# A change to a kernel

A Trainium2 kernel in raw Bass. Each change is traced through the code before it is run; then its result is given, and at the end why.

## The inputs

From the reference program:

~~~python
kernel_name = 'mk_perceiver_d4_seqx_r4_9edc8f'
~~~

The reference program's inputs, by name, type and shape:

~~~text
x: float32 [64, 32, 256]
ctx_1024: float32 [64, 257, 256]
fside_1x1xSxS2_0: float32 [1, 1, 32, 257]
mask_BxS2_ik0: int32 [64, 257]
mask_Bx1x1xS2_bf1: bool [64, 1, 1, 257]
L0_xattn_Wq_c: float32 [256, 256]
L0_xattn_bq_c: float32 [256]
L0_xattn_Wk_s: float32 [256, 256]
L0_xattn_bk_s: float32 [256]
L0_xattn_Wv_s: float32 [256, 256]
L0_xattn_bv_s: float32 [256]
L0_xattn_Wq_s: float32 [256, 256]
L0_xattn_bq_s: float32 [256]
L0_xattn_Wk_c: float32 [256, 256]
L0_xattn_bk_c: float32 [256]
L0_xattn_Wv_c: float32 [256, 256]
L0_xattn_bv_c: float32 [256]
L0_xattn_Wg: float32 [256, 512]
L0_xattn_bg: float32 [256]
L0_attn_w_q: float32 [256, 256]
L0_attn_w_k: float32 [256, 256]
L0_attn_w_v: float32 [256, 256]
L0_attn_w_o: float32 [256, 256]
L0_attn_b_o: float32 [256]
L0_ffn_ln_scale: float32 [256]
L0_ffn_ln_bias: float32 [256]
L0_ffn_attn_w: float32 [256, 256]
L0_ffn_attn_b: float32 [256]
L0_ffn_gate_w: float32 [8, 256]
L0_ffn_w1: float32 [8, 256, 1024]
L0_ffn_b1: float32 [8, 1024]
L0_ffn_w2: float32 [8, 1024, 256]
L0_ffn_b2: float32 [8, 256]
L0_ffn_next_w: float32 [256, 256]
L0_ffn_next_b: float32 [256]
L1_xattn_Wq: float32 [256, 256]
L1_xattn_bq: float32 [256]
L1_xattn_Wk: float32 [256, 256]
L1_xattn_bk: float32 [256]
L1_xattn_Wv: float32 [256, 256]
L1_xattn_bv: float32 [256]
L1_xattn_Wo: float32 [256, 256]
L1_xattn_bo: float32 [256]
L1_attn_Wq: float32 [512, 256]
L1_attn_bq: float32 [512]
L1_attn_Wk: float32 [512, 256]
L1_attn_bk: float32 [512]
L1_attn_Wv: float32 [512, 256]
L1_attn_bv: float32 [512]
L1_attn_Wo: float32 [256, 512]
L1_attn_bo: float32 [256]
L1_ffn_gamma: float32 [256]
L1_ffn_beta: float32 [256]
L1_ffn_w_q: float32 [2048, 256]
L1_ffn_keys: float32 [8, 64, 2, 128]
L1_ffn_key_in: float32 [4096, 256]
L1_ffn_key_out: float32 [4096, 256]
L2_xattn_Wq: float32 [256, 256]
L2_xattn_bq: float32 [256]
L2_xattn_Wk: float32 [256, 256]
L2_xattn_bk: float32 [256]
L2_xattn_Wv: float32 [256, 256]
L2_xattn_bv: float32 [256]
L2_xattn_Wo: float32 [256, 256]
L2_xattn_bo: float32 [256]
L2_attn_q_w: float32 [256, 256]
L2_attn_q_b: float32 [256]
L2_attn_k_w: float32 [256, 256]
L2_attn_k_b: float32 [256]
L2_attn_v_w: float32 [256, 256]
L2_attn_v_b: float32 [256]
L2_attn_o_w: float32 [256, 256]
L2_attn_o_b: float32 [256]
L2_ffn_router_w: float32 [8, 256]
L2_ffn_experts_bias: float32 [8]
L2_ffn_w1: float32 [8, 256, 512]
L2_ffn_w3: float32 [8, 256, 512]
L2_ffn_w2: float32 [8, 512, 256]
L2_ffn_sw1: float32 [1, 256, 512]
L2_ffn_sw3: float32 [1, 256, 512]
L2_ffn_sw2: float32 [1, 512, 256]
L3_xattn_Wq: float32 [256, 16, 16]
L3_xattn_Wk: float32 [256, 16, 16]
L3_xattn_Wv: float32 [256, 16, 16]
L3_xattn_Wo: float32 [16, 16, 256]
L3_attn_W_kqv: float32 [256, 768]
L3_attn_b_kqv: float32 [768]
L3_attn_W_proj: float32 [256, 256]
L3_attn_b_proj: float32 [256]
L3_attn_slopes: float32 [16]
L3_ffn_router_w: float32 [8, 256]
L3_ffn_router_bias: float32 [8]
L3_ffn_sw1: float32 [256, 512]
L3_ffn_sw3: float32 [256, 512]
L3_ffn_sw2: float32 [512, 256]
L3_ffn_ew1: float32 [8, 256, 256]
L3_ffn_ew2: float32 [8, 256, 256]
~~~

## The kernel

This version passes the check below. Parts that the changes do not touch are left out, as marked.

~~~python
from contextlib import ExitStack
import numpy as np
import concourse.bass as bass
from concourse import mybir
from concourse.alu_op_type import AluOpType as ALU
ACT = mybir.ActivationFunctionType
F32 = mybir.dt.float32
BF16 = mybir.dt.bfloat16
I32 = mybir.dt.int32
U8 = mybir.dt.uint8
U32 = mybir.dt.uint32
X = mybir.AxisListType.X
P = 128
# ... lines 14 to 16 left out
S = 32
KEYS = 257
T = B * S
NT = T // P
BT = P // S
# ... lines 22 to 62 left out
    where, at = {}, 0
# ... lines 64 to 68 left out
class Core:
# ... lines 70 to 79 left out
    def table(self, name, rows=P):
        at, n = self.where[name]
        return self.const[0:rows, at:at + n]
    def rows(self, name, n=P):
# ... lines 84 to 106 left out
def wait(engine, sem, n):
    engine.wait_ge(sem, n)
    engine.nop(nofuse=True)
def layer_norm_root(pool, nc, s, n, mean, rstd, minus_half):
    wait(pool, s["mean_ready"], n)
# ... lines 112 to 114 left out
def after(engine, sem, count, alone=False):
    if isinstance(count, int) and count < 1:
        return
    if alone:
        wait(engine, sem, count)
    else:
        engine.wait_ge(sem, count)
def staged_tiles(engine, turn, count=NT):
# ... lines 123 to 129 left out
def not_first(i):
    return not (isinstance(i, int) and i == 0)
def norm_stats(dve, nc, s, n, x_tile, stats, mean):
    nc.vector.bn_stats(stats, x_tile).then_inc(s["stats_ready"], 1)
    wait(dve, s["stats_ready"], n)
# ... lines 135 to 141 left out
def self_attention(core, tag, rope=False, alibi=False):
    nc = core.nc
    R, HH = 4, 2
# ... lines 145 to 147 left out
    with ExitStack() as ctx:
# ... lines 149 to 157 left out
        wt = {k: pack[k] for k in "qkvo"}
# ... lines 159 to 162 left out
        qT, kT = sb("qT", [P, 2, C, P]), sb("kT", [P, 2, C, P])
# ... lines 164 to 166 left out
        probsT = sb("probsT", [P, R, BT, S])
# ... lines 168 to 178 left out
        ps_s = ps("ps_s", [P, R, 512])
# ... lines 180 to 188 left out
        ident = core.table("ident")
# ... lines 190 to 213 left out
        def _(pool):
            def rotate_keys(n, slot):
# ... lines 216 to 221 left out
                nc.gpsimd.tensor_tensor(kT[:, slot], kraw[:], krot, ALU.add).then_inc(s["kT_ready"], 1)
# ... lines 223 to 234 left out
        def _(pe):
            def scores(n, slot):
# ... lines 237 to 240 left out
                pe.wait_ge(s["kT_ready"], n)
# ... lines 242 to 250 left out
            def turn_rows(i):
# ... lines 252 to 260 left out
                if there(i, -1):
                    after(pe, s["ctxT_ready"], i - 1)
                    rows = mixed[:].rearrange("p r g d -> p (r g d)")
# ... lines 264 to 287 left out
            def values(n, slot):
                after(pe, s["v_spread"], n - 1)
                if rope:
                    after(pe, scores_read, n - 1)
                pe.wait_ge(s["xnT_ready"], n)
                for b in range(BT):
                    for c in range(C):
                        by_head = wt["v"][:, c, :].rearrange("p (a r h d) -> p a h r d", a=C, r=R, h=HH)
                        for g in range(4):
                            at = slice(32 * g, 32 * g + 32)
                            last = nc.tensor.matmul(ps_v[at, b, :], xnT[:, slot, c, S * b:S * b + S],
                                                    by_head[:, g // HH, g % HH], start=(c == 0), stop=(c == C - 1),
                                                    skip_group_check=True, tile_position=(0, 32 * g))
                last.then_inc(s["v_ready"], 1)
            def weighed_values(n, slot):
                after(pe, s["ctx_normed"], n - 1)
                pe.wait_ge(s["v_spread"], n)
                wait(pe, s["probs_turned"], n)
# ... lines 306 to 337 left out
        def _(act):
# ... lines 339 to 344 left out
            def keep_context(i):
                act.wait_ge(s["turned"], i + XA + 1)
                after(act, s["y_ready"], i - 1)
                kept(ctxT[:], ps_t[:, 1], "bv").then_inc(s["ctxT_ready"], 1)
            def keep_rows(i, par):
                if there(i, XA):
                    act.wait_ge(s["turned"], i + XA + 1)
                    after(act, s["v_ready"], i + XA - 1)
                    nc.scalar.copy(xnT[:, (par + XA) % 2], ps_t[:, 0]).then_inc(s["xnT_ready"], 1)
            def keep_queries_and_keys(n, slot):
# ... lines 355 to 360 left out
                else:
                    after(act, s["scores_ready"], n - 2)
                    kept(kT[:, slot], ps_qk[:, 1], "bk").then_inc(s["kT_ready"], 1)
            def keep_rotated(n):
# ... lines 365 to 367 left out
                nc.scalar.copy(rot[:], ps_qkr[:]).then_inc(s["rot_ready"], 1)
# ... lines 369 to 484 left out
def cross_attention(core, tag, mask=None, mask_type=None):
    nc = core.nc
    K2 = KEYS - 1
    R, HH = 4, 2
    with ExitStack() as ctx:
# ... lines 490 to 496 left out
        per_batch = {k: [nc.alloc_semaphore(f"{tag}_{k}{b}") for b in range(BT)] for k in
                     """ctx_loaded k_ready kT_ready v_ready v_kept scores_ready biased_ready max_ready
                     exp_ready inv_ready share_ready tail_share_ready probs_turned_1 probs_turned_2 probsT_1 probsT_2
                     shares_turned shares_kept o_ready o_weighed oT_kept""".split()}
        pack = core.pack(tag)
        wt, wo = {k: pack[k] for k in "qkv"}, pack["o"]
        cols = {k: pack[k] for k in ("bq", "bk") if k in pack}
        rows = {k: pack[k] for k in ("bv", "bo") if k in pack}
        ctx_tail = pack["ctx_tail"]
        ctx_sb = sb("ctx_sb", [P, BT, C, K2])
# ... lines 507 to 512 left out
        kT = sb("kT", [P, BT, C, KEYS])
        v = sb("v", [P, BT, 2, D])
        scores = sb("scores", [P, BT, R, KEYS])
# ... lines 516 to 521 left out
        probsT = sb("probsT", [P, 2, 2, R, P])
# ... lines 523 to 525 left out
        ps_s = ps("ps_s", [P, R, 512])
        ps_kv = ps("ps_kv", [P, 2, K2])
        ps_p = ps("ps_p", [P, R, P])
        ps_o, ps_x = ps("ps_o", [P, 512]), ps("ps_x", [P, 512])
# ... lines 530 to 535 stand in the diff
        def _(sp):
            context = core.inputs["ctx_T"].rearrange("(c p) (t b k) -> p t b c k", p=P, b=BT, k=KEYS)
            if mask:
# ... lines 539 to 542 left out
            def load_context(i, b):
                sp.dma_start(ctx_sb[:, b], context[:, i, b, :, 0:K2]).then_inc(per_batch["ctx_loaded"][b], 16)
# ... lines 545 to 558 left out
            with sp.Fori(1, NT) as i:
                if mask:
                    wait(sp, s["mask_bias_ready"], i)
                    load_mask(i)
                for b in range(BT):
                    wait(sp, per_batch["k_ready"][b], i)
                    wait(sp, per_batch["v_ready"][b], i)
# ... lines 566 to 576 left out
        def _(pool):
# ... lines 578 to 581 left out
            def mask_bias(n):
                if mask:
                    after(pool, per_batch["biased_ready"][BT - 1], n - 1)
                    wait(pool, s["mask_loaded"], n * 16)
                    nc.gpsimd.tensor_scalar(bias[:], mask_raw[:], 0.0, MASKED, ALU.is_equal, ALU.mult).then_inc(
                        s["mask_bias_ready"], 1)
            def shares(i, at, before2):
                b, n = at
                if before2:
                    pool.wait_ge(per_batch["o_ready"][before2[0]], before2[1])
# ... lines 592 to 599 left out
            def turn(i, first, last):
                n = i + 1
                for t in range(BT):
                    ahead, before = (batch(t + k, n, first, last) for k in (1, -1))
                    if t == 0:
                        if "bo" in rows:
                            after(pool, s["x_done"], n - 1)
                            nc.gpsimd.tensor_tensor(x_plus_bo[:], core.x[:, i, :], rows["bo"][:], ALU.add).then_inc(
# ... lines 608 to 626 left out
        def _(pe):
            def turn_xn(n):
                after(pe, s["x_done"], n - 2)
                pe.wait_ge(s["xn_ready"], n)
                nc.tensor.transpose(ps_q[:, 0:P], xn[:, 0:P], ident)
                nc.tensor.transpose(ps_q[:, P:D], xn[:, P:D], ident).then_inc(s["xn_turned"], 1)
            def queries(n):
                pe.wait_ge(s["xnT_ready"], n)
                for oc in range(C):
                    for c in range(C):
                        last = nc.tensor.matmul(ps_q[:, oc * P:oc * P + P], wt["q"][:, c, oc * P:oc * P + P],
                                                xnT[:, c, :], start=(c == 0), stop=(c == C - 1))
                last.then_inc(s["q_ready"], 1)
            def tail_projections():
                for oc in range(C):
                    for c in range(C):
                        last = nc.tensor.matmul(ps_kt[:, oc * B:oc * B + B], wt["k"][:, c, oc * P:oc * P + P],
                                                ctx_tail[:, c, :], start=(c == 0), stop=(c == C - 1))
                last.then_inc(s["tail_keys_ready"], 1)
                for c in range(C):
# ... lines 647 to 668 stand in the diff
                b, n = at
                if before:
                    pe.wait_ge(per_batch["biased_ready"][before[0]], before[1])
                pe.wait_ge(s["q_spread"], n)
                pe.wait_ge(s["tail_put"], n)
                pe.wait_ge(per_batch["kT_ready"][b], n)
                for c in range(C):
                    for r in range(R):
                        of_pair = slice(32 * r, 32 * r + 32)
                        last = nc.tensor.matmul(ps_s[64 * c:64 * c + 64, r, 0:KEYS], q_by_half[of_pair, c, b, :, :],
# ... lines 679 to 697 stand in the diff
                if before:
                    pe.wait_ge(per_batch["o_weighed"][before[0]], before[1])
                pe.wait_ge(per_batch["share_ready"][b], n)
                nc.tensor.transpose(ps_share, share[:, b % 2].rearrange("p r d -> p (r d)"), ident).then_inc(
                    per_batch["shares_turned"][b], 1)
            def outputs(at):
# ... lines 704 to 706 left out
                nc.tensor.matmul(ps_out, tail_share[:, b % 2].rearrange("p r d -> p (r d)"), ident, start=True,
                                 stop=False, skip_group_check=True)
                pe.wait_ge(per_batch["v_kept"][b], n)
                pe.wait_ge(per_batch["probsT_2"][b], n)
                for c in range(C):
                    for kc in range(2):
                        for r in range(R):
                            of_pair = slice(32 * r, 32 * r + 32)
                            last = nc.tensor.matmul(
                                ps_out[of_pair, 64 * c:64 * c + 64], v[:, b, kc, c * P + 32 * r:c * P + 32 * r + 32],
                                probsT[:, b % 2, kc, r, 64 * c:64 * c + 64], start=False, stop=(kc == 1),
                                skip_group_check=True, tile_position=(0, 32 * r))
                last.then_inc(per_batch["o_ready"][b], 1)
            def tile_output(n, following):
                pe.wait_ge(per_batch["oT_kept"][BT - 1], n)
                if following is not None:
                    pe.wait_ge(s["qT_ready"], following)
                for c in range(C):
                    last = nc.tensor.matmul(ps_y, oT[:, c, :, :], wo[:, c, :], start=(c == 0), stop=(c == C - 1))
                last.then_inc(s["y_ready"], 1)
            def turn(i, first, last):
# ... lines 728 to 741 stand in the diff
                    if ahead3:
                        values(ahead3)
# ... lines 744 to 757 stand in the diff
            tile_output(NT, None)
        @block.scalar
        def _(act):
            def keep_xnT(n):
                act.wait_ge(s["xn_turned"], n)
                nc.scalar.copy(xnT[:].rearrange("p c n -> p (c n)"), ps_q).then_inc(s["xnT_ready"], 1)
            def keep_q(n):
                act.wait_ge(s["q_ready"], n)
                after(act, s["q_spread"], n - 1)
                for c in range(C):
                    if "bq" in cols:
                        last = nc.scalar.activation(qT[:, c, :], ps_q[:, c * P:c * P + P], ACT.Identity,
                                                    bias=cols["bq"][:, c:c + 1])
                    else:
                        last = nc.scalar.copy(qT[:, c, :], ps_q[:, c * P:c * P + P])
                last.then_inc(s["qT_ready"], 1)
            def keep_tail_keys():
                act.wait_ge(s["tail_keys_ready"], 1)
                for c in range(C):
                    if "bk" in cols:
                        last = nc.scalar.activation(k_tail[:, c, :], ps_kt[:, c * B:c * B + B], ACT.Identity,
                                                    bias=cols["bk"][:, c:c + 1])
# ... lines 780 to 795 stand in the diff
                act.wait_ge(per_batch["max_ready"][b], n)
                for r in pairs:
                    last = nc.scalar.activation(scores[:, b, r, :], scores[:, b, r, :], ACT.Exp,
# ... lines 799 to 801 left out
            def keep_probs(at, before2):
                b, n = at
                act.wait_ge(per_batch["probs_turned_1"][b], n)
                if before2:
                    act.wait_ge(per_batch["o_ready"][before2[0]], before2[1])
                nc.scalar.copy(probsT[:, b % 2, 0], ps_p[:]).then_inc(per_batch["probsT_1"][b], 1)
            def keep_shares(at, before2):
                b, n = at
                act.wait_ge(per_batch["shares_turned"][b], n)
                if before2:
                    act.wait_ge(per_batch["o_weighed"][before2[0]], before2[1])
                nc.scalar.copy(shareT[:, b % 2], ps_share).then_inc(per_batch["shares_kept"][b], 1)
            def turn(i, first, last):
                n = i + 1
                for t in range(BT):
                    now, before2, ahead, ahead3 = (batch(t + k, n, first, last) for k in (0, -2, 1, 3))
                    keep_probs(now, before2)
# ... lines 819 to 822 left out
                    if ahead3:
                        keep_keys(ahead3)
                    if not last and t == 1:
                        keep_xnT(n + 1)
# ... lines 827 to 838 stand in the diff
        def _(dve):
            def tile_stats(i, n):
                norm_stats(dve, nc, s, n, core.x[:, i, :], stats[:], mean[:])
# ... lines 842 to 854 left out
            def keep_tail_values():
                dve.wait_ge(s["tail_values_ready"], 1)
                if "bv" in rows:
                    nc.vector.tensor_tensor(v_tail[:], ps_vt, rows["bv"][0:B], ALU.add).then_inc(s["tail_values"], 1)
                else:
                    nc.vector.tensor_copy(v_tail[:], ps_vt).then_inc(s["tail_values"], 1)
            def maxima(at):
# ... lines 862 to 866 left out
                wait(dve, per_batch["scores_ready"][b], n)
                for r in range(R):
                    last = nc.vector.tensor_tensor_reduce(scores[:, b, r], ps_s[:, r, 0:KEYS],
                                                          bias[:, b] if mask else bias[:], 1.0, MASKED, ALU.add,
                                                          ALU.max, big[:, b, r:r + 1])
                last.then_inc(per_batch["biased_ready"][b], 1)
# ... lines 873 to 894 stand in the diff
                dve.wait_ge(per_batch["exp_ready"][b], n)
                nc.vector.reciprocal(rinv[:, b, :], rsum[:, b, :]).then_inc(per_batch["inv_ready"][b], 1)
            def weigh(at, before):
                b, n = at
                if before:
                    dve.wait_ge(per_batch["oT_kept"][before[0]], before[1])
# ... lines 901 to 909 left out
            def add_output(i, n):
                dve.wait_ge(s["y_ready"], n)
                if "bo" in rows:
# ... lines 913 to 916 left out
            def turn(i, first, last):
                n = i + 1
                for t in range(BT):
                    now, before, before2, ahead, ahead2, ahead3 = (batch(t + k, n, first, last)
                                                                   for k in (0, -1, -2, 1, 2, 3))
                    if not last and t == 0:
                        tile_stats(i + 1, n + 1)
                    if not first and t == 0:
# ... lines 925 to 931 stand in the diff
                        keep_values(ahead3)
                    if ahead:
                        inverse(ahead)
                    weigh(now, before)
                    if not last and t == 0:
                        tile_normed(i + 1, n + 1)
            tile_stats(0, 1)
# ... lines 939 to 947 stand in the diff
            all_tiles(dve, turn)
            add_output(NT - 1, NT)
def complex_attention(core, tag):
# ... lines 951 to 955 left out
    with ExitStack() as ctx:
# ... lines 957 to 965 left out
        bq, bk, bv, bo = (pack["b" + k] for k in "qkvo")
# ... lines 967 to 975 left out
        probs, probsT = sb("probs", [P, S]), sb("probsT", [P, S])
# ... lines 977 to 979 left out
        ps_s, ps_y = ps("ps_s", [P, 512])[:, 0:S], ps("ps_y", [P, 512])[:, 0:D]
# ... lines 981 to 983 left out
        ident = core.table("ident")
# ... lines 985 to 1016 left out
        def _(pe):
# ... lines 1018 to 1041 left out
            def turn_xn(n):
                after(pe, s["xnT_ready"], n - 1)
                pe.wait_ge(s["xn_ready"], n)
                for c in range(C):
                    last = nc.tensor.transpose(ps_t[:, chunk(c)], xn[:, chunk(c)], ident)
                last.then_inc(s["xn_turned"], 1)
# ... lines 1048 to 1059 left out
            def scores(n, slot):
# ... lines 1061 to 1073 left out
            def weighed_rows(n, slot):
                after(pe, s["x_done"], n - 1)
                pe.wait_ge(s["z_kept"], n)
                wait(pe, s["probs_turned"], n)
# ... lines 1078 to 1100 left out
        def _(act):
            def keep_products():
                act.wait_ge(s["m_ready"], 1)
                nc.scalar.copy(m[:], ps_m[:]).then_inc(s["m_kept"], 1)
            def keep_xnT(n, slot):
                after(act, s["scores_ready"], n - 2)
                act.wait_ge(s["xn_turned"], n)
                nc.scalar.copy(xnT[:, slot].rearrange("p c n -> p (c n)"), ps_t).then_inc(s["xnT_ready"], 1)
# ... lines 1109 to 1119 left out
            def keep_z(n, slot):
                after(act, s["y_ready"], n - 2)
                act.wait_ge(s["z_ready"], n)
                nc.scalar.copy(z[:, slot, :], ps_z).then_inc(s["z_kept"], 1)
# ... lines 1124 to 1138 left out
        def _(dve):
            def spread_bv():
                nc.vector.tensor_copy(bv_rows[:], bv.unsqueeze(2).broadcast_to([P, CE, P])).then_inc(s["bv_spread"], 1)
# ... lines 1142 to 1151 left out
            def maxima(n):
                dve.wait_ge(s["scores_ready"], n)
                nc.vector.tensor_reduce(big[:], ps_s, X, ALU.max, negate=True).then_inc(s["max_ready"], 1)
                dve.wait_ge(s["max_ready"], n)
                nc.vector.tensor_scalar(minus_big[:], big[:], float(scale), None, ALU.mult).then_inc(s["bias_ready"], 1)
            def turn_probs(n):
                dve.wait_ge(s["exp_ready"], n)
                after(dve, s["y_ready"], n - 1)
                nc.vector.transpose(probsT[:], probs[:]).then_inc(s["probs_turned"], 1)
# ... lines 1161 to 1189 left out
def gated_cross_attention(core, tag):
    nc = core.nc
    K2 = KEYS - 1
    scale = float(1.0 / np.sqrt(D))
    with ExitStack() as ctx:
# ... lines 1195 to 1204 left out
        wt = core.pack(tag)
        wg = wt["Wg"]
        cols = {k: wt[k] for k in ("bq_c", "bk_c", "bk_s", "bq_s", "bv_s_col")}
        rows = {k: wt[k] for k in ("bv_c", "bv_s", "bg")}
# ... lines 1209 to 1233 left out
        ident, ones = core.table("ident"), core.table("ones")
        block = ctx.enter_context(nc.Block())
        @block.sync
        def _(sp):
# ... lines 1238 to 1251 left out
            def load_rows(i):
                for b in range(BT):
                    sp.dma_start(ctx_rows[:, b], by_row[i, b, 0:K2, :].rearrange("(k p) d -> p k d", p=P)).then_inc(
# ... lines 1255 to 1260 left out
            with sp.Fori(1, NT) as i:
                wait(sp, s["s1_ready"], i)
                load_context(i)
                wait(sp, s["rows_used"], i)
                load_rows(i)
        @block.gpsimd
        def _(pool):
            def last_key(n):
                pool.wait_ge(s["rows_loaded"], n * (16 * (BT + 1)))
                wait(pool, s["inv1_ready"], n)
# ... lines 1271 to 1280 left out
        def _(pe):
# ... lines 1282 to 1290 left out
            def weight_products():
# ... lines 1292 to 1295 left out
                for k, (weight, bias) in enumerate((("Wk_s", "bq_c"), ("Wq_s", "bk_c"), ("Wq_c", "bk_s"),
                                                    ("Wk_c", "bq_s"))):
                    for oc in range(C):
                        product(ps_s1[:, C * k + oc:C * k + oc + 1], lambda h: wt[weight][:, h, chunk(oc)],
# ... lines 1300 to 1303 left out
                for oc in range(C):
                    last = product(ps_x[:, oc * D:oc * D + D], lambda h: wt["Wv_s"][:, h, chunk(oc)],
# ... lines 1306 to 1310 left out
            def turn_xn(n):
                after(pe, s["c2s_kept"], n - 3)
                pe.wait_ge(s["xn_ready"], n)
                for c in range(C):
                    last = nc.tensor.transpose(ps_t[:, chunk(c)], xn[:, chunk(c)], ident)
                last.then_inc(s["xn_turned"], 1)
            def projections(n):
                pe.wait_ge(s["xnT_ready"], n)
                pe.wait_ge(s["products_kept"], 1)
                after(pe, s["g_kept"], n - 1)
                after(pe, s["s2c_kept"], n - 2)
                product(ps_q_bk, lambda c: xnT[:, c, :], lambda c: w_latent[:, c:c + 1])
                product(ps_k_bq, lambda c: w_context[:, c:c + 1], lambda c: xnT[:, c, :])
                for a, m in enumerate((m_context, m_latent)):
                    for oc in range(C):
                        last = product(ps_m[:, chunk(2 * a + oc)], lambda c: m[:, c, chunk(oc)],
                                       lambda c: xnT[:, c, :])
                last.then_inc(s["projected"], 1)
            def scores(n):
                after(pe, s["ip_kept"], n - 1)
                pe.wait_ge(s["ctx_loaded"], n * (32 * C))
                wait(pe, s["g_kept"], n)
# ... lines 1333 to 1336 left out
                for b in range(BT):
                    at = slice(S * b, S * b + S)
                    dst = ps_x[64 * (b % 2):64 * (b % 2) + 64, S * (b // 2):S * (b // 2) + S]
                    for c in range(C):
# ... lines 1341 to 1349 stand in the diff
                    last = product(ps_s1[at, 0:KEYS], lambda c: folded[:, c, at], lambda c: ctxT[:, c, b, :])
                last.then_inc(s["s1_ready"], 1)
            def interpolate(n):
                after(pe, s["z_kept"], n - 2)
                wait(pe, s["probs2_ready"], n)
# ... lines 1355 to 1360 left out
            def turn_probs(n):
                pe.wait_ge(s["exp1_ready"], n)
                after(pe, s["pc_kept"], n - 1)
                for kc in range(2):
                    last = nc.tensor.transpose(ps_probs[:, chunk(kc)], probs1[:, chunk(kc)], ident)
                last.then_inc(s["probs1_turned"], 1)
            def values(n):
                pe.wait_ge(s["terms_kept"], n)
                after(pe, s["s2c_kept"], n - 1)
                product(ps_v[:, 0:D], lambda c: xnT[:, c, :], lambda c: wt["Wv_c_T"][:, c, :]).then_inc(s["v_ready"], 1)
            def context_attention(n, ahead):
                if ahead:
                    pe.wait_ge(s["terms_kept"], n + 1)
                pe.wait_ge(s["v_kept"], n)
                pe.wait_ge(s["ip_kept"], n)
                nc.tensor.matmul(ps_v[:, 0:D], ip[:], v[:], start=True, stop=True).then_inc(s["s2c_ready"], 1)
            def weighed_context(n):
                pe.wait_ge(s["rows_loaded"], n * (16 * (BT + 1)))
                wait(pe, s["probs1T_ready"], n)
# ... lines 1380 to 1386 left out
            def turn_gate_in(n):
                wait(pe, s["pc_kept"], n)
                after(pe, s["gate_in_ready"], n - 1)
                pe.wait_ge(s["s2c_kept"], n)
                for c in range(C):
                    nc.tensor.transpose(ps_gate[:, chunk(C + c)], s2c[:, chunk(c)], ident)
                for c in range(C):
                    last = nc.tensor.transpose(ps_gate[:, chunk(c)], pc[:, chunk(c)], ident)
                last.then_inc(s["gate_in_turned"], 1)
            def latent_attention(n):
                pe.wait_ge(s["gate_in_ready"], n)
                product(ps_c2s, lambda c: gate_in[:, c, :], lambda c: wt["Wv_s_T"][:, c, :]).then_inc(
                    s["c2s_ready"], 1)
            def gate_product(n):
                if not isinstance(n, int) or n < NT:
                    pe.wait_ge(s["ip_kept"], n + 1)
                product(ps_y[:, 0:D], lambda c: gate_in[:, c, :], lambda c: n_gate[:, c, :], stop=False)
                product(ps_y[:, 0:D], lambda c: gate_in[:, C + c, :], lambda c: wg[:, C + c, :], start=False).then_inc(
# ... lines 1405 to 1414 stand in the diff
                    projections(n + 1)
                if now:
                    interpolate(n)
                    turn_probs(n)
                if now and not_first(i):
# ... lines 1420 to 1424 left out
                if ahead:
                    values(n + 1)
# ... lines 1427 to 1433 left out
        def _(act):
# ... lines 1435 to 1437 left out
            def keep_products():
# ... lines 1439 to 1442 left out
                nc.scalar.copy(constants[:], ps_s1[:, 16:18]).then_inc(s["products_kept"], 1)
            def keep_xnT(n):
                act.wait_ge(s["xn_turned"], n)
                nc.scalar.copy(xnT[:].rearrange("p c n -> p (c n)"), ps_t[:, 0:D]).then_inc(s["xnT_ready"], 1)
# ... lines 1447 to 1469 left out
            def keep_probs(n):
                after(act, s["pc_ready"], n - 1)
                act.wait_ge(s["probs1_turned"], n)
                nc.scalar.copy(probs1T[:].rearrange("p k n -> p (k n)"), ps_probs).then_inc(s["probs1T_ready"], 1)
            def keep_gate_in(n):
                after(act, s["z_ready"], n - 1)
                act.wait_ge(s["gate_in_turned"], n)
                nc.scalar.copy(gate_in[:].rearrange("p c n -> p (c n)"), ps_gate[:]).then_inc(s["gate_in_ready"], 1)
            def gate_exps(n):
                act.wait_ge(s["z_kept"], n)
# ... lines 1480 to 1489 stand in the diff
                    latent_exps(n)
                if ahead:
                    keep_projections(n + 1)
                if now:
                    keep_probs(n)
                if now and not_first(i):
# ... lines 1496 to 1501 left out
        def _(dve):
# ... lines 1503 to 1511 left out
            def keep_gate_bias():
                dve.wait_ge(s["gate_bias_ready"], 1)
                nc.vector.tensor_tensor(gate_bias[:], ps_y[:, 0:D], rows["bg"][:], ALU.add).then_inc(s["gate_bias"], 1)
# ... lines 1515 to 1548 left out
            def keep_values(n):
                after(dve, s["s2c_ready"], n - 1)
                dve.wait_ge(s["v_ready"], n)
                nc.vector.tensor_tensor(v[:], ps_v[:, 0:D], rows["bv_c"][:], ALU.add).then_inc(s["v_kept"], 1)
# ... lines 1553 to 1558 left out
            def keep_latent_attention(n):
                after(dve, s["diff_ready"], n - 1)
                dve.wait_ge(s["c2s_ready"], n)
                nc.vector.tensor_tensor(c2s[:], ps_c2s, rows["bv_s"][:], ALU.add).then_inc(s["c2s_kept"], 1)
# ... lines 1563 to 1580 left out
            def turn(i, now, ahead, ahead2):
# ... lines 1582 to 1591 left out
                if now and not_first(i):
# ... lines 1593 to 1597 left out
                if isinstance(i, int) and i == 0:
                    dve.wait_ge(s["x_rest"], 16)
                if ahead2:
# ... lines 1601 to 1611 stand in the diff
            staged_tiles(dve, turn)
            keep_latent_attention(NT)
            keep_gate(NT)
            differences(NT - 1, NT)
            apply_gate(NT - 1, NT)
def fixed_experts_ffn(core, tag):
# ... lines 1618 to 1623 left out
    with ExitStack() as ctx:
# ... lines 1625 to 1650 left out
        ident = core.table("ident")
        block = ctx.enter_context(nc.Block())
        @block.sync
        def _(sp):
# ... lines 1655 to 1657 left out
            with sp.Fori(0, E) as e:
                wait(sp, s["w1_used"], e + 1)
                sp.dma_start(w1[:], w1_by_expert[e]).then_inc(s["w1_loaded"], 16)
                sp.dma_start(b1[:], core.inputs[w + "b1_col"][e]).then_inc(s["w1_loaded"], 16)
                wait(sp, s["w2_used"], e + 1)
# ... lines 1663 to 1740 left out
        def _(act):
            act.sem_inc(s["w1_used"], 1)
            act.sem_inc(s["w2_used"], 1)
# ... lines 1744 to 1754 left out
            def gelus(n):
# ... lines 1756 to 1765 left out
                act.sem_inc(s["w1_used"], 1)
            def keep_expert_output(n):
# ... lines 1768 to 1774 left out
                act.sem_inc(s["w2_used"], 1)
# ... lines 1776 to 1845 left out
def normed_features(core, tag, xnT_all, router=None, prefetch=None):
    nc = core.nc
    E = 8
    with ExitStack() as ctx:
# ... lines 1850 to 1872 left out
        ident = core.table("ident")
        block = ctx.enter_context(nc.Block())
        @block.sync
        def _(sp):
            if router:
                sp.dma_start(rw[:], core.inputs[weights]).then_inc(s["weights_loaded"], 16)
                sp.dma_start(rb[:], core.rows(bias_row)).then_inc(s["weights_loaded"], 16)
# ... lines 1880 to 1882 left out
        def _(pool):
            wait(pool, s["mean_ready"], NT)
# ... lines 1885 to 1889 left out
        def _(pe):
            if router:
                pe.wait_ge(s["weights_loaded"], 32)
            def turn_xn(slot, i):
                pe.wait_ge(s["xn_ready"], i + 1)
                after(pe, s["bank_read"], i - 1)
                for c in range(C):
                    last = nc.tensor.transpose(ps_t[:, slot, c, :], xn[:, slot, c * P:c * P + P], ident)
                last.then_inc(s["xn_turned"], 1)
# ... lines 1899 to 1908 left out
        def _(act):
            def keep_xnT(slot, i):
                act.wait_ge(s["xn_turned"], i + 1)
                if router:
                    after(act, s["logits_ready"], i - 1)
                    nc.scalar.copy(xnT[:, slot], ps_t[:, slot]).then_inc(s["xnT_ready"], 1)
                nc.scalar.copy(xnT_all[:, :, bass.ts(i, P)], ps_t[:, slot]).then_inc(s["bank_read"], 1)
            def keep_logits(slot, i):
                if router:
                    act.wait_ge(s["logits_ready"], i + 1)
                    nc.scalar.copy(logits[:, i, :], ps_r[:, slot]).then_inc(s["logits_kept"], 1)
# ... lines 1920 to 1927 left out
        def _(dve):
# ... lines 1929 to 1933 left out
            wait(dve, s["rstd_ready"], 1)
# ... lines 1935 to 1943 left out
            def step(ins, name):
                ins.then_inc(then[name], 1)
                wait(dve, then[name], 1)
# ... lines 1947 to 1999 left out
class BlockWeights:
# ... lines 2001 to 2008 left out
    def load(self, sp, first):
        for e in range(self.count):
            for k in range(self.ups):
                sp.dma_start(self.up[:, e, k], self.views[k][first + e]).then_inc(self.loaded, 16)
            sp.dma_start(self.down[:, e], self.views[self.ups][first + e]).then_inc(self.loaded, 16)
def sorted_experts_ffn(core, tag, router, routed, shared, trailing, out=None):
# ... lines 2015 to 2017 left out
    RING = 4
# ... lines 2019 to 2027 left out
    with ExitStack() as ctx:
# ... lines 2029 to 2088 left out
        ident = core.table("ident")
# ... lines 2090 to 2101 left out
        def _(sp):
            sp.dma_start(rw[:], core.inputs[weights_name]).then_inc(s["weights_loaded"], 16)
            sp.dma_start(rb[:], core.rows(bias_name)).then_inc(s["weights_loaded"], 16)
# ... lines 2105 to 2132 left out
        def _(pool):
            for g in range(NG):
                wait(pool, s["mean_ready"], GT * (g + 1))
# ... lines 2136 to 2159 left out
        def _(pe):
            def turn_xn(i):
                pe.wait_ge(s["xn_ready"], i + 1)
                after(pe, s["xnT_ready"], i - 1)
                for c in range(C):
                    last = nc.tensor.transpose(ps_x[:, i % 2, c * P:c * P + P], xn_all[:, i, c * P:c * P + P], ident)
                last.then_inc(s["xn_turned"], 1)
# ... lines 2167 to 2177 left out
                nc.tensor.matmul(ps_r[:, at], core.table("earlier"),
                                 chosen_in[:, tiles(g), :].rearrange("p t e -> p (t e)"), start=True, stop=False)
# ... lines 2180 to 2185 left out
            def turn_rows(n):
                which, i = order[n]
                if which == "routed":
                    pe.wait_ge(rows_loaded[i % RING], 16 * (i // RING + 1))
                    rows = xs[:, i % RING, :]
                else:
                    rows = xn_all[:, i, :]
# ... lines 2193 to 2259 left out
        def _(act):
            def keep_xnT(i):
                act.wait_ge(s["xn_turned"], i + 1)
                after(act, s["logits_ready"], i - 1)
                nc.scalar.copy(xsT[:, i % 2].rearrange("p c n -> p (c n)"), ps_x[:, i % 2, 0:D]).then_inc(
                    s["xnT_ready"], 1)
            def keep_logits(i):
                act.wait_ge(s["logits_ready"], i + 1)
                nc.scalar.copy(logits[:, i, :], ps_logits[i % 2][:, 0:E]).then_inc(s["logits_kept"], 1)
# ... lines 2269 to 2272 left out
            def keep_rowsT(n):
# ... lines 2274 to 2276 left out
                nc.scalar.copy(xsT[:, n % 2].rearrange("p c n -> p (c n)"), ps_x[:, n % 2, 0:D]).then_inc(
                    s["xsT_ready"], 1)
            def activate(n):
# ... lines 2280 to 2282 left out
                rows = hidden[:, n % 2, 0:w.hidden]
# ... lines 2284 to 2507 left out
PH = 8
NK = 64
K8 = 8
EN = PH * K8
# ... lines 2512 to 2523 left out
def normed_and_folded(core, tag, xnT_all, folded, norm_scale, norm_bias, key_in, key_out, units_loaded):
# ... lines 2525 to 2528 left out
    with ExitStack() as ctx:
# ... lines 2530 to 2536 left out
        w_q, keys = sb("w_q", [P, 2 * PH, D]), sb("keys", [P, 2 * PH, NK])
# ... lines 2538 to 2544 left out
        ident = core.table("ident")
# ... lines 2546 to 2626 left out
def chosen_units(core, tag, xnT_all, folded, norm_scale, norm_bias, key_in, key_out, units_loaded):
    nc = core.nc
    J = NK // 2
    K = 8
    TC = NK // K
    JS = J // K
    W3 = 3
    with ExitStack() as ctx:
# ... lines 2635 to 2646 left out
        first = sb("first", [P, 2, TC, P], BF16)
# ... lines 2648 to 2664 left out
        ps_p = ps("ps_p", [P, 2, 512])[:, :, 0:TC * J].rearrange("p h (j n) -> p h j n", j=J)
# ... lines 2666 to 2669 left out
        ident = core.table("ident")
# ... lines 2671 to 2712 left out
        def _(pe):
# ... lines 2714 to 2728 left out
            def build_plane(tile, k):
# ... lines 2730 to 2732 left out
                for token in range(TC):
                    for half in range(2):
                        rows = slice(EN * half, EN * half + EN)
# ... lines 2736 to 2966 left out
def packed(d):
    where, used = {}, set()
    for tag, items in PACKS.items():
        at, arrays, where[tag] = 0, [], {}
        for key, kind, name in items:
# ... lines 2972 to 2984 left out
            rows = d[name].shape[0] if kind == "rows" else P
# ... lines 2986 to 3002 left out
        core = Core(nc, inputs, x_sb, const, where, packs)
# ... lines 3004 to 3044 left out
def laid_out(inputs):
    a = {k: np.asarray(v) for k, v in inputs.items()}
    table, where, rows = constant_tables()
# ... lines 3048 to 3127 left out
~~~

## The check

Each version is built for the chip and then run in the instruction-level simulator with its race detector on. The run must end, and the outputs must be finite and agree with the reference within bounds. A version can fail by a data race, a semaphore race, a deadlock, NaN or inf, wrong values, a read of memory that it has not written, or a refusal by the build. The simulator fills memory that was never written with NaN and refuses most reads of bytes that still belong to an earlier tile.

## Change 1, to the kernel above

~~~diff
--- before.py
+++ after.py
@@ -530,6 +530,13 @@
         ps_out, ps_share, ps_kt = ps_o[:, 0:P], ps_o[:, P:2 * P], ps_o[:, 256:256 + C * B]
         ps_q, ps_y = ps_x[:, 0:D], ps_x[:, D:2 * D]
         ps_vt = ps_p[0:B].rearrange("p r k -> p (r k)")[:, 0:D]
+        def halves(bank):
+            return bank.rearrange("p (a k) -> p a k", a=2)
+        first_keys = (halves(ps_s[:, 0]), halves(ps_s[:, 2]), ps_kv[:])
+        first_values = (halves(ps_s[:, 1]), halves(ps_s[:, 3]), halves(ps_p[:].rearrange("p r k -> p (r k)")))
+        ps_p2 = ps_kv[:].rearrange("p a (r k) -> p (a r) k", r=2)
+        def is_draining(t, last):
+            return last and t >= 1
         ident = core.table("ident")
         block = ctx.enter_context(nc.Block())
         @block.sync
@@ -647,22 +654,23 @@
                     last = nc.tensor.matmul(ps_vt, ctx_tail[:, c, :], wt["v"][:, c, :],
                                             start=(c == 0), stop=(c == C - 1))
                 last.then_inc(s["tail_values_ready"], 1)
-            def keys(at, before):
+            def keys(at, before, dst=ps_kv):
                 b, n = at
                 pe.wait_ge(per_batch["ctx_loaded"][b], n * 16)
                 if before:
                     pe.wait_ge(per_batch["v_kept"][before[0]], before[1])
                 for oc in range(C):
                     for c in range(C):
-                        last = nc.tensor.matmul(ps_kv[:, oc, :], wt["k"][:, c, oc * P:oc * P + P],
+                        last = nc.tensor.matmul(dst[:, oc, :], wt["k"][:, c, oc * P:oc * P + P],
                                                 ctx_sb[:, b, c, :], start=(c == 0), stop=(c == C - 1))
                 last.then_inc(per_batch["k_ready"][b], 1)
-            def values(at):
+            def values(at, dst=ps_kv):
                 b, n = at
-                pe.wait_ge(per_batch["kT_ready"][b], n)
+                if dst is ps_kv:
+                    pe.wait_ge(per_batch["kT_ready"][b], n)
                 for kc in range(2):
                     for c in range(C):
-                        last = nc.tensor.matmul(ps_kv[:, kc, :], ctx_sb[:, b, c, kc * P:kc * P + P],
+                        last = nc.tensor.matmul(dst[:, kc, :], ctx_sb[:, b, c, kc * P:kc * P + P],
                                                 wt["v"][:, c, :], start=(c == 0), stop=(c == C - 1))
                 last.then_inc(per_batch["v_ready"][b], 1)
             def score(at, before):
@@ -679,19 +687,23 @@
                                                 kT[of_pair, b, c, :], start=True, stop=True,
                                                 tile_position=(32 * r, 64 * c))
                 last.then_inc(per_batch["scores_ready"][b], 1)
-            def turn_probs_1(at, before):
+            def turn_probs_1(at, before, draining):
                 b, n = at
                 if before:
-                    pe.wait_ge(per_batch["probsT_2"][before[0]], before[1])
+                    pe.wait_ge(per_batch["probsT_1" if draining else "probsT_2"][before[0]], before[1])
                 pe.wait_ge(per_batch["exp_ready"][b], n)
                 for r in range(R):
                     last = nc.tensor.transpose(ps_p[:, r, :], scores[:, b, r, 0:P], ident)
                 last.then_inc(per_batch["probs_turned_1"][b], 1)
-            def turn_probs_2(at):
+            def turn_probs_2(at, before, draining):
                 b, n = at
-                pe.wait_ge(per_batch["probsT_1"][b], n)
+                if draining:
+                    pe.wait_ge(per_batch["v_kept"][BT - 1], n)
+                    pe.wait_ge(per_batch["probsT_2"][before[0]], before[1])
+                else:
+                    pe.wait_ge(per_batch["probsT_1"][b], n)
                 for r in range(R):
-                    last = nc.tensor.transpose(ps_p[:, r, :], scores[:, b, r, P:K2], ident)
+                    last = nc.tensor.transpose((ps_p2 if draining else ps_p)[:, r, :], scores[:, b, r, P:K2], ident)
                 last.then_inc(per_batch["probs_turned_2"][b], 1)
             def turn_shares(at, before):
                 b, n = at
@@ -728,14 +740,16 @@
                 n = i + 1
                 for t in range(BT):
                     now, before, ahead, ahead2, ahead3 = (batch(t + k, n, first, last) for k in (0, -1, 1, 2, 3))
-                    turn_probs_1(now, before)
+                    if first and t == 0:
+                        pe.wait_ge(per_batch["v_kept"][2], 1)
+                    turn_probs_1(now, before, is_draining(t - 1, last))
                     if ahead3:
                         keys(ahead3, ahead2)
                     if not first and t == 0:
                         tile_output(n - 1, n)
                     if not last and t == 1:
                         turn_xn(n + 1)
-                    turn_probs_2(now)
+                    turn_probs_2(now, before, is_draining(t, last))
                     turn_shares(now, before)
                     if ahead2:
                         score(ahead2, ahead)
@@ -744,14 +758,20 @@
                     outputs(now)
                     if not last and t == 1:
                         queries(n + 1)
-            turn_xn(1)
             core.wait_for_pack(pe)
             tail_projections()
+            keys((0, 1), None, first_keys[0])
+            values((0, 1), first_values[0])
+            turn_xn(1)
+            keys((1, 1), None, first_keys[1])
             queries(1)
-            for b in range(3):
-                keys((b, 1), (b - 1, 1) if b else None)
-                values((b, 1))
+            values((1, 1), first_values[1])
+            keys((2, 1), None, first_keys[2])
             pe.wait_ge(s["tail_values"], 1)
+            values((2, 1), first_values[2])
+            for b in range(2):
+                pe.wait_ge(per_batch["kT_ready"][b], 1)
+                pe.wait_ge(per_batch["v_kept"][b], 1)
             score((0, 1), None)
             score((1, 1), (0, 1))
             all_tiles(pe, turn)
@@ -780,16 +800,16 @@
                     else:
                         last = nc.scalar.copy(k_tail[:, c, :], ps_kt[:, c * B:c * B + B])
                 last.then_inc(s["tail_keys"], 1)
-            def keep_keys(at):
+            def keep_keys(at, src=ps_kv):
                 b, n = at
                 act.wait_ge(per_batch["k_ready"][b], n)
                 after(act, per_batch["scores_ready"][b], n - 1)
                 for c in range(C):
                     if "bk" in cols:
-                        last = nc.scalar.activation(kT[:, b, c, 0:K2], ps_kv[:, c, :], ACT.Identity,
+                        last = nc.scalar.activation(kT[:, b, c, 0:K2], src[:, c, :], ACT.Identity,
                                                     bias=cols["bk"][:, c:c + 1])
                     else:
-                        last = nc.scalar.copy(kT[:, b, c, 0:K2], ps_kv[:, c, :])
+                        last = nc.scalar.copy(kT[:, b, c, 0:K2], src[:, c, :])
                 last.then_inc(per_batch["kT_ready"][b], 1)
             def exps(at, pairs):
                 b, n = at
@@ -827,12 +847,13 @@
                     keep_shares(now, before2)
                     if ahead:
                         exps(ahead, range(1, R))
-            keep_xnT(1)
             core.wait_for_pack(act)
             keep_tail_keys()
+            keep_keys((0, 1), first_keys[0])
+            keep_xnT(1)
+            keep_keys((1, 1), first_keys[1])
             keep_q(1)
-            for b in range(3):
-                keep_keys((b, 1))
+            keep_keys((2, 1), first_keys[2])
             exps((0, 1), range(R))
             all_tiles(act, turn)
         @block.vector
@@ -873,22 +894,22 @@
                 dve.wait_ge(per_batch["biased_ready"][b], n)
                 nc.vector.tensor_scalar(minus_big[:, b, :], big[:, b, :], -1.0, None, ALU.mult).then_inc(
                     per_batch["max_ready"][b], 1)
-            def keep_values(at):
+            def keep_values(at, src=ps_kv):
                 b, n = at
                 dve.wait_ge(per_batch["v_ready"][b], n)
                 after(dve, per_batch["o_ready"][b], n - 1)
                 if "bv" in rows:
-                    last = nc.vector.tensor_tensor(v[:, b], ps_kv[:], rows["bv"][:].unsqueeze(1).broadcast_to(
+                    last = nc.vector.tensor_tensor(v[:, b], src[:], rows["bv"][:].unsqueeze(1).broadcast_to(
                         [P, 2, D]), ALU.add)
                 else:
-                    last = nc.vector.tensor_copy(v[:, b], ps_kv[:])
+                    last = nc.vector.tensor_copy(v[:, b], src[:])
                 last.then_inc(per_batch["v_kept"][b], 1)
-            def keep_probs(at, before2):
+            def keep_probs(at, before2, draining):
                 b, n = at
                 dve.wait_ge(per_batch["probs_turned_2"][b], n)
                 if before2:
                     dve.wait_ge(per_batch["o_ready"][before2[0]], before2[1])
-                nc.vector.tensor_copy(probsT[:, b % 2, 1], ps_p[:]).then_inc(per_batch["probsT_2"][b], 1)
+                nc.vector.tensor_copy(probsT[:, b % 2, 1], ps_p2 if draining else ps_p[:]).then_inc(per_batch["probsT_2"][b], 1)
             def inverse(at):
                 b, n = at
                 after(dve, per_batch["share_ready"][b], n - 1)
@@ -925,7 +946,7 @@
                         add_output(i - 1, n - 1)
                     if not last and t == 2:
                         spread_q(n + 1)
-                    keep_probs(now, before2)
+                    keep_probs(now, before2, is_draining(t, last))
                     if ahead2:
                         maxima(ahead2)
                     if ahead3:
@@ -939,9 +960,10 @@
             tile_normed(0, 1)
             core.wait_for_pack(dve)
             keep_tail_values()
+            keep_values((0, 1), first_values[0])
             spread_q(1)
-            for b in range(3):
-                keep_values((b, 1))
+            for b in (1, 2):
+                keep_values((b, 1), first_values[b])
             maxima((0, 1))
             inverse((0, 1))
             maxima((1, 1))
@@ -1341,9 +1363,6 @@
                         last = nc.tensor.matmul(dst, ctx_sel[:, c, SEL * b:SEL * b + SEL], g[:, c, at], start=False,
                                                 stop=(c == C - 1), skip_group_check=True)
                 last.then_inc(s["s2_ready"], 1)
-                if not (isinstance(n, int) and n == 1):
-                    wait(pe, s["pc_kept"], n - 1)
-                    pe.sem_inc(s["rows_used"], 1)
                 after(pe, s["exp1_ready"], n - 1)
                 for b in range(BT):
                     at = slice(S * b, S * b + S)
@@ -1405,10 +1424,13 @@
                     s["z_ready"], 1)
             def turn(i, now, ahead, ahead2):
                 n = i + 1
+                if ahead:
+                    turn_xn(n + 1)
+                if now and not_first(i):
+                    wait(pe, s["pc_kept"], n - 1)
+                    pe.sem_inc(s["rows_used"], 1)
                 if now:
                     scores(n)
-                if ahead:
-                    turn_xn(n + 1)
                 if now and not_first(i):
                     turn_gate_in(n - 1)
                 if ahead:
@@ -1480,10 +1502,10 @@
                 nc.scalar.activation(e[:], z[:], ACT.Exp, scale=-1.0).then_inc(s["e_ready"], 1)
             def turn(i, now, ahead, ahead2):
                 n = i + 1
+                if ahead:
+                    keep_xnT(n + 1)
                 if now:
                     context_exps(n)
-                if ahead:
-                    keep_xnT(n + 1)
                 if now and not_first(i):
                     keep_gate_in(n - 1)
                 if now:
@@ -1601,11 +1623,11 @@
                     norm_stats(dve, nc, s, n + 2, core.x[:, i + 2, :], stats[:], mean[:])
                 if now:
                     keep_context(n)
-                if ahead:
-                    keep_values(n + 1)
                 if ahead2:
                     after(dve, s["xn_turned"], n + 1)
                     normed(dve, nc, s, n + 2, core.x[:, i + 2, :], xn[:], mean[:], rstd[:])
+                if ahead:
+                    keep_values(n + 1)
                 if now and not_first(i):
                     apply_gate(i - 1, n - 1)
             dve.wait_ge(s["x_first"], 16)
~~~

### Trace

1. Hunks in order.
- Cross attention, names: `first_keys` (`ps_s` banks 0 and 2, `ps_kv`), `first_values` (`ps_s` banks 1 and 3, `ps_p`), `ps_p2` (a view of `ps_kv`), `is_draining`.
- PE `keys`/`values` take `dst`; `values` skips `kT_ready` when `dst` is not `ps_kv`.
- PE `turn_probs_1/2` choose other waits and `ps_p2` while draining.
- PE `turn` gains a `v_kept[2]` wait at the first trip.
- PE prologue is interleaved, with `kT_ready` and `v_kept` waits for b=0,1.
- ACT `keep_keys` takes `src`; its prologue is reordered.
- DVE `keep_values` takes `src`, `keep_probs` reads `ps_p2` while draining; its prologue is reordered.
- Gated attention: `rows_used` increment moves out of `scores`; `turn_xn`, `keep_xnT` and `normed` move earlier.

2. Shapes. `ps_s[:, 0]` is [P,512], and a=2 gives [P,2,256], one 2 KiB bank. `ps_p` flattens to 512 and splits likewise. `ps_p2` from [P,2,256] with r=2 has strides 256 and 128, which merge into [P,4,128]. That equals `probsT[:, b % 2, 1]`, so the copy is legal. Each matmul writes 256 columns of one bank. `dst is ps_kv` compares the tensor itself, and on PE `first_keys[2]` only goes to `keys`.

3. Prologue waits, run by hand.
- PE: tail projections, keys0, values0, turn_xn(1), keys1, queries(1), values1, keys2, `tail_values`, values2, the four waits, score0, score1.
- ACT: tail keys, keys0, xnT1, keys1, q1, keys2, exps0.
- DVE: tail values, values0, spread_q(1), values1, values2, maxima0.
- `queries(1)` needs `xnT_ready`, which needs keep_keys0 and `xn_turned`, both fed earlier on PE. `spread_q(1)` needs keep_q(1), behind keys1, issued before queries. `values((2,1))` needs `tail_values`, DVE's first item after the pack. No cycle appears.

4. Does values2 overwrite `ps_vt`, which lies in `ps_p`? `pe.wait_ge(s["tail_values"], 1)` stands directly before it. Does score0 overwrite the borrowed `ps_s` banks? Banks 0 and 2 are read by keep_keys0/1, banks 1 and 3 by keep_values0/1. The loop waits on `kT_ready` and `v_kept` for b=0 and b=1, so all four banks are free.

5. First trip, t=0. `turn_probs_1` writes `ps_p`, still the source of keep_values2; the new `pe.wait_ge(per_batch["v_kept"][2], 1)` covers this. Then `keys((3,1),(2,1))` writes `ps_kv`, last read by ACT's keep_keys2. Its wait `v_kept[2]` no longer implies `kT_ready[2]`, because values2 went to `ps_p`. Is the read ordered otherwise? `turn_probs_1`, issued earlier on PE, waits `exp_ready[0]` at 1, and ACT does exps((0,1)) after keep_keys2. The Trainium skill's tensor engine page calls ACT a strict FIFO, so this increment stands behind the read. The increment line of `exps` is left out, but the transposes need the full exponentials.

6. Middle trip: `is_draining` is false for t and t-1, so waits and operands equal the old ones. `values(ahead3)` defaults to `ps_kv` and keeps its `kT_ready` wait. Counts per semaphore are one per batch and tile as before, so SP's `k_ready`/`v_ready` waits still match.

7. Last trip, n=NT.
- t=0: old form; keys3 and values3 use `ps_kv`; DVE keep_values3 raises `v_kept[3]` to NT.
- t=1: `turn_probs_1` waits `probsT_2[0]`, the old form, right because DVE read `ps_p` at t=0. `turn_probs_2` waits `v_kept[3]` and `probsT_2[0]`, then writes `ps_kv`.
- t=2: `turn_probs_1` waits `probsT_1[1]`; ACT was the only reader of `ps_p` at t=1. `turn_probs_2` waits `probsT_2[1]`, DVE's read of `ps_kv`. t=3 is alike.
- DVE passes `is_draining(t, last)`, the same flag as PE.

8. `outputs(now)` reads `probsT[:, b % 2, 0]`, written by ACT. Earlier the `probsT_1[b]` wait in `turn_probs_2` ordered it; draining drops that. The printed waits in `outputs` are `v_kept[b]` and `probsT_2[b]`, and neither follows from ACT's copy. Three lines, 704 to 706, are left out. `outputs` opens `ps_out` in the bank `ps_o`, where ACT reads `ps_share` in `keep_shares(now)`. The Trainium skill's PSUM page makes a TensorE write beside a ScalarE read of one bank a collision, so the passing version needs an order behind `shares_kept[b]`. ACT does `keep_probs(now)` before `keep_shares(now)`, so such an order also covers `probsT_1[b]`. The exact line is unseen; this remains the main exposure.

9. Gated attention, the moved wait. `wait(pe, s["pc_kept"], n - 1)` now precedes `scores(n)`. Could the pc copy for n-1 need scores(n)? DVE calls `keep_context(n)` under `now` in its own turn; its body is left out, but if it is the pc copy, tile n-1 is kept one turn earlier. The condition `not_first(i)` equals the old n != 1, so `rows_used` totals agree. SP waits `s1_ready` i, then `rows_used` i; the increment comes before scores(i+1), which needs only the context load made in that same SP trip before the rows wait.

10. `turn_xn(n+1)` now precedes scores(n). It needs `c2s_kept` n-2 and `xn_ready` n+1. DVE normed n+1 in the turn before, now ahead of `keep_values`. `xnT` is single: its printed readers for tile n, `projections(n)` and `values(n)`, stand in PE's previous turn, and matmuls complete in program order, so `xn_turned` n+1 follows them. ACT's `keep_xnT(n+1)` before `context_exps(n)` matches PE's order. `latent_attention(n-1)` waits `gate_in_ready`, which ACT raises after keep_xnT(n+1), so a half shared by `ps_t` and `ps_c2s` stays ordered. The allocation of `ps_t` is left out.

11. DVE `normed` for n+2 waits `xn_turned` n+1, issued first in PE's turn, so it cannot be held by `keep_values(n+1)`. The later `v_kept` is wanted by `context_attention(n+1)` only. No cycle is seen.

12. Weighing: every borrowed bank has a wait that names its reader, or an ACT increment behind it. The riskiest new access is the drain's read of `probsT[:, b % 2, 0]`, closed by ACT's order of `keep_probs` before `keep_shares` together with the bank order that `outputs` needs. The next is `turn_xn` against unseen bank sharing. Forecast: the version should pass; if it fails, a data race is likeliest.

Verdict before the run: it passes the check (chance of passing: 80 in 100).

### Result

The version failed with a data race.

~~~text
PsumBankConflict: PSUM bank conflict (core 0): PE WRITE(l0x_bank6) and the earlier DVE READ(l0x_bank6) both use PSUM bank 6, partitions 0-31, and nothing orders them: the earlier instruction is DVE instruction #10 and engine PE is only synchronized with DVE instructions through #9.
Prior Instruction I-725 : DVE TensorTensor wait:S[l0x_v_ready]>=1 out=[dt.float32@l0x_v_set:[[256, 128], [1, 256]]] in=[dt.float32@l0x_bank6_set:[[512, 128], [1, 256]], dt.float32@weights0_0_set+4618:[[5386, 128], [1, 256]]] op=AluOpType.add  update:S[l0x_v_kept]++1
Current Instruction I-261 :  PE Matmult wait:S[l0x_g_kept]>=1 out=[dt.float32@l0x_bank6_set+256:[[512, 128], [1, 1]]] in=[dt.float32@l0x_vectors_set+4:[[8, 128], [1, 1]], dt.float32@l0x_xnT_set:[[256, 128], [1, 128]]] start_tensor_calc=True stop_tensor_calc=False tile_size=(128, 128) tile_position=(0, 0) 
~~~

## Trying a fix

DVE #10 is `keep_values(1)`: it reads columns 0 to 255 of `l0x_bank6` and raises `v_kept`. The PE matmul is the first product of `projections(2)`: it writes one column at 256 of that bank and carries `g_kept` >= 1. Other columns of one bank still collide. `projections` waits for no `v_kept`. Before the change, `keep_values(n + 1)` stood before `normed` for n + 2, so `xn_ready` 2, then `xn_turned` and `xnT_ready` 2, implied `keep_values(1)`. The last hunk swapped them, and that chain now reaches only `normed`, DVE #9 or earlier. Steps 10 and 11 missed this. A repair can order `projections(n)` behind `v_kept` n - 1. A wait in `projections` does so for every tile and keeps the earlier `normed`. The printed cross attention shows no equal slip.

~~~diff
--- before.py
+++ after.py
@@ -1340,4 +1340,5 @@
                 pe.wait_ge(s["xnT_ready"], n)
                 pe.wait_ge(s["products_kept"], 1)
+                after(pe, s["v_kept"], n - 1)
                 after(pe, s["g_kept"], n - 1)
                 after(pe, s["s2c_kept"], n - 2)
~~~

The wait names the increment of the conflicting read. `keep_values(n - 1)` needs `v_ready` n - 1 and `s2c_ready` n - 2; both come from PE's previous turn, so no cycle appears. The next `v_kept` increment needs `values(n)`, issued after this wait, so the count is safe. The remaining risk is a second fault that the first hid: `turn_xn` moved ahead of `scores` with the bank layout left out, or the drain in cross attention. A pass is likelier than not. Chance of passing: 80 in 100.

The patched version passed the check.

The patched version passed, which confirms that `after(pe, s["v_kept"], n - 1)` closes the reported conflict; it was not run on a chip. The patch cures the fault. It puts `projections(n)` behind `keep_values(n - 1)` again, as the old chain did, and keeps `normed` early. Restoring the old DVE order would also mend it, but takes back that hunk. No hunk was tested alone. That the write is the first product of `projections(2)` is likely, since the allocation of `ps_q_bk` is left out.

## Why change 1 failed

The deciding rule is that two engines on one PSUM bank, in the same 32-partition quadrant, need an order even at disjoint columns. It comes from the message and from the Trainium skill's PSUM page. Before the change the order of DVE's own instructions protected the read, through `xn_ready`, though no wait of `projections` named it. `context_attention(1)` does wait for `v_kept`, but it also waits for `terms_kept` of tile 2, so it likely comes after `projections(2)`.

On a chip. By the same page a chip would be harmed wherever the two overlap: `PSUM_COLLISION` and mostly wrong data in the read. How often they would overlap is not run.

The trace in hindsight. Step 11 went wrong. It took the DVE swap of `normed` and `keep_values(n + 1)`, asked only whether a cycle arises, and stated that "The later `v_kept` is wanted by `context_attention(n+1)` only". That assumed that the only need for the read to be finished is a printed `v_kept` wait. Step 10 had already noted that `normed` now stands "ahead of `keep_values`", but followed only `xnT` and the half shared by `ps_t` and `ps_c2s` from there.

The question to put was what `xn_ready` had implied before the swap, and which of the waits printed in `projections` would still cover the read of `ps_v`.

Step 12 weighed the borrowed banks of cross attention, ranked the `probsT` read as riskiest and put `turn_xn` against unseen bank sharing next. The patched version keeps that drain code and passed, so the simulator found no race there. The trace named shared banks in gated attention only for `turn_xn`, with `ps_t` and `ps_c2s`, and not for `ps_v`.

To carry over. When a read of PSUM is moved behind a semaphore increment on the same engine, list every instruction that the increment releases on other engines and check that each access to that bank in the same 32-partition quadrant, at any column, is still ordered behind the read, by its own wait or through another chain.
